# A change to a kernel

A Trainium2 kernel in raw Bass. Each change is traced through the code before it is run; then its result is given, and at the end why.

## The inputs

The reference program's inputs, by name, type and shape:

~~~text
L0_attn_x: float32 [4, 1024, 128]
L0_attn_w_down_q: float32 [64, 128]
L0_attn_w_down_kv: float32 [64, 128]
L0_attn_w_up_q: float32 [1024, 64]
L0_attn_w_up_k: float32 [1024, 64]
L0_attn_w_up_v: float32 [1024, 64]
L0_attn_w_out: float32 [128, 1024]
L0_attn_ln_scale: float32 [128]
L0_attn_ln_bias: float32 [128]
L0_ffn_router_kernel_DE: float32 [128, 8]
L0_ffn_kernel_gating_EDF: float32 [8, 128, 256]
L0_ffn_kernel_up_EDF: float32 [8, 128, 256]
L0_ffn_kernel_down_EFD: float32 [8, 256, 128]
~~~

## The kernel

This version passes the check below. Parts that the changes do not touch are left out, as marked.

~~~python
from contextlib import ExitStack
from itertools import count
import numpy as np
import concourse.bass as bass
from concourse import mybir
F32 = mybir.dt.float32
F32R = mybir.dt.float32r
F16 = mybir.dt.float16
BF16 = mybir.dt.bfloat16
U32 = mybir.dt.uint32
ALU = mybir.AluOpType
ACT = mybir.ActivationFunctionType
AX = mybir.AxisListType.X
P = 128
B, S, D = 4, 1024, 128
H, DH = 16, 64
# ... lines 17 to 21 left out
TILES = S // P
HALF = 512
CHUNKS = S // HALF
PAIRS = H // 2
STEPS = 16
FT = F // P
VW = 130
VLO = VW - DH
WBLOCKS = 5
GROUPS = PAIRS * B
LAST = GROUPS - 1
EXPERT_UNITS = CHUNKS * E
TURNS = EXPERT_UNITS * FT
ROUTE_TURNS = (22, 24, 25, 26, 27, 28, 29, 29)
SPLIT_LAG = 2
DOWN_LAG = 4
HALF_TILES = HALF // P
ROUTE = 17
PROJ = ((1, 0), (1, 1), (0, 0), (0, 1))
SCANS = 2 * TILES
SCORE_BANKS, JOB_BANKS = 3, 3
KEY_TILES = 2 * STEPS
LAG = 3
PROJ_STEPS = (0, 2, 4, 6)
# ... lines 46 to 72 stand in the diff
        if g and s == attn_steps(g)[c]:
            jobs.append((3, ("attn", g - 1, c)))
        if g and s == out_steps(g)[c]:
            jobs.append((3, ("out", g - 1, c)))
    if g % B == 0 and s in (W_TURN_STEP, MIX_STEP):
# ... lines 78 to 87 stand in the diff
FIRST_SIDES = [k for k in range(JOB_BANKS) if k != BANK_OF[("turn", LAST, 1)]]
def low_parts_done(step):
    own = POOL_STEPS if step % STEPS in POOL_STEPS else DVE_STEPS
    return own is POOL_STEPS, len(own) * (step // STEPS) + own.index(step % STEPS) + 1
def program(nc, x, w_pairs, w_out, w_down, ln_scale, ln_bias, router, w_gate, w_up, w_dn,
            rope_cos, rope_sin, identity, expert_rows, expert_ids, out):
    with ExitStack() as ctx:
        def sb(name, shape, dt=F32, where=ctx):
            return where.enter_context(nc.sbuf_tensor(name, shape, dt))
        def sem(name):
            return ctx.enter_context(nc.semaphore(name))
        psum = ctx.enter_context(nc.psum_tensor("psum", [P, 8, HALF], F32))
        score_ps = [psum[:, i] for i in range(SCORE_BANKS)]
        bank = [psum[:, SCORE_BANKS + i] for i in range(JOB_BANKS)]
# ... lines 102 to 109 left out
        first_ps = [bank[k] for k in FIRST_SIDES]
# ... lines 111 to 120 left out
        oacc = sb("oacc", [D, B, S])
# ... lines 122 to 125 left out
        o_now = sb("o_now", [D, S])
# ... lines 127 to 131 left out
        with ExitStack() as phase:
            def sb1(name, shape, dt=F32):
                return sb(name, shape, dt, phase)
            cos_sb = sb1("cos_sb", [P, S])
            sin_sb = sb1("sin_sb", [P, S])
            c_both = [[sb1(f"c_both{i}{b}", [P, S], F16) for b in range(B)] for i in range(2)]
# ... lines 138 to 141 left out
            t_sin = [sb1(f"t_sin{i}", [P, HALF]) for i in range(2)]
            t_swapped = [sb1(f"t_swapped{i}", [P, HALF]) for i in range(2)]
            rot = [sb1(f"rot{i}", [P, S]) for i in range(2)]
            qk_hi = [[sb1(f"qk_hi{p}{i}", [P, S], F16) for i in range(2)] for p in range(2)]
            qk_lo = [[sb1(f"qk_lo{p}{i}", [P, S], F16) for i in range(2)] for p in range(2)]
            q_both, k_twice = [[], []], [[], []]
            for i in range(2):
                for h in range(2):
                    q_both[i].append(sb1(f"q_both{i}{h}", [P, S], F16))
                    k_twice[i].append(sb1(f"k_twice{i}{h}", [P, S], F16))
# ... lines 152 to 156 left out
            q_max = [sb1(f"q_max{h}", [DH + 1, S], F16) for h in range(2)]
            k_ones = [sb1(f"k_ones{h}", [DH + 1, S], F16) for h in range(2)]
            max_all = [sb1(f"max_all{h}", [P, TILES]) for h in range(2)]
            max_turned = [sb1(f"max_turned{h}", [TILES, P], F16) for h in range(2)]
            probs = [sb1(f"probs{i}", [P, 2, HALF]) for i in range(4)]
            probs_lo = [sb1(f"probs_lo{i}", [P, 2, HALF], F16) for i in range(4)]
            o_rden = [sb1(f"o_rden{i}", [P, 4]) for i in range(2)]
            attn = sb1("attn", [P, TILES, P])
            o_part = [sb1(f"o_part{c}", [D, HALF]) for c in range(CHUNKS)]
            aT_hi = sb1("aT_hi", [P, S], F16)
            aT_lo = sb1("aT_lo", [P, S], F16)
            wo_raw = sb1("wo_raw", [P, D])
            wo_hi = sb1("wo_hi", [P, D], F16)
# ... lines 170 to 176 stand in the diff
            n_front = [probs[0][:].rearrange("p a (t d) -> p (a t) d", d=D), attn[:]]
            hT = probs[1][:].rearrange("p a n -> p (a n)")
            c_hi = probs[2][:].rearrange("p a n -> p (a n)").bitcast(F16)[:, 0:S]
            c_lo = probs[3][:].rearrange("p a n -> p (a n)").bitcast(F16)[:, 0:S]
            var_y = sb1("var_y", [P, B * TILES])
            rstd_y = sb1("rstd_y", [P, B * TILES])
            sdev_y = sb1("sdev_y", [P, B * TILES])
            shift_y = sb1("shift_y", [P, B * TILES])
        stage = [raw_two[:, k % 2 * E * F:(k % 2 + 1) * E * F] for k in range(3)]
        router_sb = sb("router_sb", [D, E])
# ... lines 187 to 215 left out
        zT = sb("zT", [D, S])
        zT_hi = sb("zT_hi", [D, S], F32R)
        zT_lo = sb("zT_lo", [D, S], F32R)
# ... lines 219 to 226 left out
        wT = sb("wT", [2 * E, S], F32R)
        act_sb = [sb(f"act_sb{i}", [P, HALF]) for i in range(2)]
        wrow_sb = [sb(f"wrow_sb{i}", [P, HALF]) for i in range(2)]
        actw_sb = [sb(f"actw_sb{i}", [P, HALF]) for i in range(2)]
        fuse = [sb(f"fuse{i}", [P, HALF]) for i in range(4)]
        f_hi = [sb(f"f_hi{i}", [P, HALF], F32R) for i in range(4)]
        f_lo = [sb(f"f_lo{i}", [P, HALF], F32R) for i in range(4)]
        dT = sb("dT", [D, HALF])
        consts_in, tables_in, eps_set, fills_done = sem("consts_in"), sem("tables_in"), sem("eps_set"), sem("fills_done")
        x_in = [sem(f"x_in{b}") for b in range(B)]
        x_first, x_rest = sem("x_first"), sem("x_rest")
        ln_stats, ln_moments, ln_sdev, ln_rstd = sem("ln_stats"), sem("ln_moments"), sem("ln_sdev"), sem("ln_rstd")
        ln_steps, y_sdev, ln_y_inverse = sem("ln_steps"), sem("y_sdev"), sem("ln_y_inverse")
        n_turned, h_done = sem("n_turned"), sem("h_done")
        c_ready, c_hi_done, c_lo_done, c_in = sem("c_ready"), sem("c_hi_done"), sem("c_lo_done"), sem("c_in")
        shift_done, n_ready = sem("shift_done"), [sem(f"n_ready{b}") for b in range(B)]
        rows_ready, cv_hi_done, cv_done = sem("rows_ready"), sem("cv_hi_done"), sem("cv_done")
        raw_in, w_hi_done, w_done = sem("raw_in"), sem("w_hi_done"), sem("w_done")
        wo_in, w_turned_ready, wv_done, mix_ready = sem("wo_in"), sem("w_turned_ready"), sem("wv_done"), sem("mix_ready")
        wo_hi_done, wo_done = sem("wo_hi_done"), sem("wo_done")
        proj_ready, proj_taken = sem("proj_ready"), sem("proj_taken")
        swap_in = [sem("swap_in0"), sem("swap_in1")]
        diff_ready, base_ready, ahead_done, scan_done = (
            sem("diff_ready"), sem("base_ready"), sem("ahead_done"), sem("scan_done"))
        turn_ready, turn_taken, k_diff_done = sem("turn_ready"), sem("turn_taken"), sem("k_diff_done")
        out_ready, attn_taken, aT_hi_done = sem("out_ready"), sem("attn_taken"), sem("aT_hi_done")
# ... lines 253 to 259 stand in the diff
        lo_dve, lo_pool = sem("lo_dve"), sem("lo_pool")
        pv_done, o_recip, o_done = sem("pv_done"), sem("o_recip"), sem("o_done")
        o_moved, o_turned, y_done, res_done, x1_done = (
            sem("o_moved"), sem("o_turned"), sem("y_done"), sem("res_done"), sem("x1_done"))
        econsts_in, rows_loaded, rows_done = sem("econsts_in"), sem("rows_loaded"), sem("rows_done")
        stage_in = [sem(f"stage_in{i}") for i in range(3)]
        stage_hi, stage_lo, down_lo = sem("stage_hi"), sem("stage_lo"), sem("down_lo")
        st_done, mv_done, dev_done, inv_done = (
            [sem(f"{name}{k}") for k in range(3)] for name in ("st_done", "mv_done", "dev_done", "inv_done"))
        n1_done, z_done, nf_done = sem("n1_done"), sem("z_done"), sem("nf_done")
        z_turned, z_copied, z_hi_done, z_lo_done = sem("z_turned"), sem("z_copied"), sem("z_hi_done"), sem("z_lo_done")
        logits_ready, route_dve, route_act = sem("logits_ready"), sem("route_dve"), sem("route_act")
        w_turned, wT_done = sem("w_turned"), sem("wT_done")
        gate_ready, wrow_ready, up_ready, down_done = (
            sem("gate_ready"), sem("wrow_ready"), sem("up_ready"), sem("down_done"))
        act_done, wrow_done, actw_done = sem("act_done"), sem("wrow_done"), sem("actw_done")
        fuse_done, f_hi_done, f_lo_done = sem("fuse_done"), sem("f_hi_done"), sem("f_lo_done")
        dT_done, d_turned, d_taken, result_done, stored = (
            sem("dT_done"), sem("d_turned"), sem("d_taken"), sem("result_done"), sem("stored"))
# ... lines 279 to 281 left out
        FRONT_TILES = [slice(0, TILES), slice(TILES, B * TILES)]
# ... lines 283 to 291 left out
        def _(sp):
            sp.dma_start(batch_of(x_front, 0), in_dram(x, 0)).then_inc(x_in[0], 16)
            for dst, src in first_consts:
                sp.dma_start(dst[:], src).then_inc(consts_in, 16)
            def load_blocks(pair):
                sp.dma_start(w_raw[:], w_pairs[bass.ds(pair, 1)].rearrange("a p c n -> p (a c) n")).then_inc(raw_in, 16)
            def load_output(pair):
                sp.dma_start(wo_raw[:], w_out[bass.ds(pair, 1)].rearrange("a p n -> (a p) n")).then_inc(wo_in, 16)
            load_blocks(0)
            load_output(0)
            for dst, src in tables:
                sp.dma_start(dst[:], src).then_inc(tables_in, 16)
            for b in range(1, B):
                sp.dma_start(batch_of(x_front, b), in_dram(x, b)).then_inc(x_in[b], 16)
            def put_latents(b):
                for part, (src, done) in enumerate(((c_hi, c_hi_done), (c_lo, c_lo_done))):
                    sp.wait_ge(done, b + 1)
                    for i in range(2):
                        sp.dma_start(c_both[i][b][part * DH:(part + 1) * DH, :],
                                     src[i * DH:(i + 1) * DH, :]).then_inc(c_in, 16)
            def swap_rows(n, j):
                sp.wait_ge(proj_taken, 4 * n + (j + 1))
                if n or j >= 2:
                    sp.wait_ge(rope_sum, 4 * n + (j - 1))
                for odd in range(2):
# ... lines 317 to 328 stand in the diff
                sp.wait_ge(qk_lo_done, 2 * n + 2)
                if n >= 2:
                    sp.wait_ge(scores_ready, KEY_TILES * (n - 1))
                put(q_both[par][h][0:DH, :], qk_hi[par][0], h, both_in[h])
                put(k_twice[par][h][0:DH, :], qk_hi[par][1], h, both_in[h])
                put(k_twice[par][h][DH:P, :], qk_hi[par][1], h, both_in[h])
                put(q_both[par][h][DH:P, :], qk_lo[par][0], h, both_in[h])
            def put_score(n, h):
                if n:
                    sp.wait_ge(scores_ready, n * KEY_TILES - (KEY_TILES // 2) * (1 - h))
                put(q_max[h][0:DH, :], qk_hi[n % 2][0], h, score_in[h])
                put(k_ones[h][0:DH, :], qk_lo[n % 2][1], h, score_in[h])
            def put_rows(n, h):
                sp.wait_ge(turn_taken, 2 * n + (h + 1))
                sp.dma_start(q_max[h][DH:DH + 1, :], max_turned[h][:]).then_inc(rows_put[h], 16)
            put_latents(0)
            for j in range(4):
# ... lines 346 to 361 stand in the diff
            for n in range(2):
                sp.dma_start(stage[n], experts[n][0]).then_inc(stage_in[n], 16)
            for g in range(LAST):
                if g:
# ... lines 366 to 373 stand in the diff
                put_both(g + 1, 1)
                if g < LAST - 1:
                    swap_rows(g + 2, 2)
# ... lines 377 to 391 stand in the diff
                sp.dma_start(dst[:], src).then_inc(econsts_in, 16)
            sp.wait_ge(stage_lo, 1)
            sp.dma_start(stage[2], experts[2][0]).then_inc(stage_in[2], 16)
            sp.wait_ge(scores_ready, KEY_TILES * LAST + KEY_TILES // 2 + 1)
            for b in range(1, B):
                sp.dma_start(batch_of(x_all, b), in_dram(x, b)).then_inc(x_rest, 16)
            sp.wait_ge(scores_ready, KEY_TILES * PAIRS * B)
            sp.dma_start(rows_in[:], expert_rows).then_inc(rows_loaded, 16)
            for b in range(B):
                sp.wait_ge(result_done, b + 1)
                sp.dma_start(in_dram(out, b), batch_of(x_all, b)).then_inc(stored, 16)
            sp.wait_ge(stored, 16 * B)
        @block.tensor
        def _(pe):
            def free(before):
                if before is None:
                    return
                kind, n, at = before
                if kind == "proj":
                    pe.wait_ge(proj_taken, 4 * n + (at + 1))
                elif kind == "diff":
                    pe.wait_ge(ahead_done, SCANS * n + (at + 1))
                elif kind == "base":
                    pe.wait_ge(scan_done, SCANS * n + (at + 1))
                elif kind == "turn":
                    pe.wait_ge(turn_taken, 2 * n + (at + 1))
                elif kind == "attn":
                    pe.wait_ge(attn_taken, 2 * n + (at + 1))
                elif kind == "out":
                    pe.wait_ge(out_copied, 2 * n + (at + 1))
                elif kind == "wturn":
                    pe.wait_ge(wv_done, n + 1)
                else:
                    pe.wait_ge(wo_done, n + 1)
            def project(n, j, bank):
                a, t = PROJ[j]
                if j == 0 and n % B == 0:
                    pe.wait_ge(w_done, n // B + 1)
                for w in (w_hi, w_lo):
                    mm = pe.matmul(bank, w[:, a, :], c_both[a][n % B][:, t * HALF:(t + 1) * HALF],
# ... lines 432 to 451 stand in the diff
                pe.transpose(bank[:, 0:P], w_raw[:, 4, :], ident[:]).then_inc(w_turned_ready, 1)
            def mix_output(pair, bank):
                pe.wait_ge(wv_done, pair + 1)
                pe.wait_ge(wo_in, 16 * pair + 16)
                pe.matmul(bank[:, 0:D], wv_turned[:], wo_raw[:], start=True, stop=True).then_inc(mix_ready, 1)
            def turn_attention(m, bank, c):
                pe.wait_ge(o_done, m * 4 + (3 + c))
                for t in range(HALF // P):
                    mm = pe.transpose(bank[:, t * P:(t + 1) * P], attn[:, c * (HALF // P) + t, :], ident[:])
                mm.then_inc(out_ready, 1)
            def project_out(m, bank, c):
# ... lines 463 to 465 left out
                for k, (w, a) in enumerate(((wo_hi, aT_hi), (wo_lo, aT_hi), (wo_hi, aT_lo))):
                    mm = pe.matmul(bank, w[:], a[:, c * HALF:(c + 1) * HALF], start=k == 0, stop=k == 2)
                mm.then_inc(out_ready, 1)
            def score(g, s, i, first):
                par, h, qh, kp = g % 2, s // 8, s % 8 // 4, s % 4
                tile = 2 * s + i
                at = tile % SCORE_BANKS
                if tile >= SCORE_BANKS:
                    pe.wait_ge(probs_done, g * KEY_TILES + (tile - SCORE_BANKS + 1))
                elif not first:
                    pe.wait_ge(probs_done, g * KEY_TILES - ((KEY_TILES - 1 - at) % SCORE_BANKS))
# ... lines 477 to 481 left out
                pe.matmul(score_ps[at], k_twice[par][h][:, k0:k0 + P],
                          q_both[par][h][:, qh * HALF:(qh + 1) * HALF], start=True, stop=False)
                mm = pe.matmul(score_ps[at], k_ones[h][:, k0:k0 + P],
                               q_max[h][:, qh * HALF:(qh + 1) * HALF], start=False, stop=True)
                mm.then_inc(scores_ready, 1)
            def values(g, s, i, first):
                t = s % STEPS
# ... lines 489 to 496 left out
                for q in range(4):
# ... lines 498 to 501 left out
                    pe.matmul(acc[:, 0:DH], high[:, q * P:(q + 1) * P, 1], v[:, VLO:VW], start=False, stop=False,
# ... lines 503 to 507 left out
            def run(job):
                kind, n, at = job
                dst = bank[BANK_OF[job]]
                free(BEFORE[job])
                if kind == "proj":
                    project(n, at, dst)
                elif kind in ("diff", "base"):
                    scan(kind, n, at, dst)
                elif kind == "turn":
                    turn_maxima(n, at, dst)
                elif kind == "attn":
                    turn_attention(n, dst, at)
                elif kind == "out":
                    project_out(n, dst, at)
                elif kind == "wturn":
# ... lines 523 to 525 left out
            def attend(g, beside=None):
                for s in range(STEPS):
                    jobs = jobs_in(g, s)
                    for k in range(4):
# ... lines 530 to 533 left out
                        for place, job in jobs:
                            if place == k:
                                run(job)
                    if beside:
                        beside(s)
            def turn_tokens(side, src, at, signal, banks=side_ps):
                for t in range(HALF_TILES):
                    mm = pe.transpose(banks[side][:, t * P:(t + 1) * P], src(at * HALF_TILES + t), ident[:])
# ... lines 542 to 561 left out
            def hidden(dst, w_hi, w_lo, e, ft, c):
                f0 = e * F + ft * P
                for k, (w, z) in enumerate(((w_hi, zT_hi), (w_lo, zT_hi), (w_hi, zT_lo))):
                    mm = pe.matmul(dst, w[:, f0:f0 + P], z[:, c * HALF:(c + 1) * HALF], start=k == 0, stop=k == 2)
# ... lines 566 to 578 left out
            def spread_weights(b, u, first):
# ... lines 580 to 584 left out
                pe.matmul(wrow_ps, rows_r[:, e * P:(e + 1) * P], wT[:, c * HALF:(c + 1) * HALF],
# ... lines 586 to 640 left out
            def first_input(s):
# ... lines 642 to 647 left out
                if s == INPUT_TURN:
                    pe.wait_ge(out_copied, 2 * LAST)
# ... lines 650 to 663 left out
            def latents(b):
# ... lines 665 to 667 left out
                for c in range(CHUNKS):
                    mm = pe.matmul(latent_ps[:, c, :], wd_sb[:], hT[:, c * HALF:(c + 1) * HALF], start=True, stop=True)
# ... lines 670 to 672 left out
                for t in range(TILES):
                    mm = pe.matmul(rows_ps[:, t * DH:(t + 1) * DH], hT[:, t * P:(t + 1) * P], wd_sb[:, DH:P],
                                   start=True, stop=True)
                mm.then_inc(rows_ready, 1)
            pe.wait_ge(consts_in, 16 * len(first_consts))
            turn_batch(0)
            latents(0)
            pe.wait_ge(c_in, 64)
            for job in FRONT_PROJ[0]:
                run(job)
            turn_batch(1)
            latents(1)
            for job in FRONT_SCANS[0]:
# ... lines 686 to 699 stand in the diff
            pe.wait_ge(c_in, 64 * B)
            pe.wait_ge(fills_done, FILLS)
            for g in range(LAST):
                attend(g)
            attend(LAST, first_input)
            for s in range(STEPS, STEPS + LAG):
                for i in range(2):
                    values(LAST, s - LAG, i, False)
            turn_routing(0)
            for c in range(CHUNKS):
                turn_attention(LAST, last_ps[c], c)
            for c in range(CHUNKS):
                project_out(LAST, last_ps[CHUNKS + c], c)
# ... lines 713 to 723 left out
        def _(act):
# ... lines 725 to 727 left out
            def part_heads(pair):
                act.wait_ge(w_turned_ready, pair + 1)
                src = bank[BANK_OF[("wturn", pair, 0)]]
                for h in range(2):
                    rows = slice(h * DH, (h + 1) * DH)
                    last = act.activation(wv_turned[rows, rows], src[rows, rows], ACT.Copy)
                last.then_inc(wv_done, 1)
            def split_output(pair):
                act.wait_ge(mix_ready, pair + 1)
                act.activation(wo_hi[:], bank[BANK_OF[("mix", pair, 0)]][:, 0:D], ACT.Copy).then_inc(wo_hi_done, 1)
# ... lines 738 to 743 left out
            def normalise_batch(b):
                act.wait_ge(shift_done, 1)
                act.wait_ge(n_turned, b - 1)
                for t in range(TILES):
                    at = b * TILES + t
                    last = act.activation(n_front[1 - b % 2][:, t, :], x_front[:, at, :], ACT.Identity, scale=rstd_y[:, at:at + 1],
                                          bias=shift_y[:, at:at + 1])
# ... lines 751 to 755 left out
                act.activation(hT, flat(turn_ps), ACT.Identity, scale=scale_sb[:], bias=bias_sb[:]).then_inc(h_done, 1)
            def split_latents(b):
                act.wait_ge(c_ready, b + 1)
                if b:
                    act.wait_ge(c_in, 64 * b)
                act.activation(c_hi, flat(latent_ps), ACT.Copy).then_inc(c_hi_done, 1)
            def split_rows(b):
                act.wait_ge(rows_ready, b + 1)
                act.activation(cv[b][:, :, 0:DH], rows_ps.rearrange("p (t d) -> p t d", d=DH), ACT.Copy).then_inc(cv_hi_done, 1)
            def split_rotated(n, j):
                a, t = PROJ[j]
# ... lines 767 to 774 stand in the diff
            def look_ahead(n, m):
                act.wait_ge(diff_ready, SCANS * n + (m + 1))
                if n or m >= 2:
                    act.wait_ge(scan_done, SCANS * n + (m - 1))
                act.activation(ahead[m % 2], bank[BANK_OF[("diff", n, m)]], ACT.Relu).then_inc(ahead_done, 1)
            def split_attention(m, c, src=None):
                act.wait_ge(out_ready, 4 * m + (c + 1))
                act.activation(aT_hi[:, c * HALF:(c + 1) * HALF], bank[BANK_OF[("attn", m, c)]] if src is None else src, ACT.Copy).then_inc(aT_hi_done, 1)
            def copy_projected(m, c, src=None):
                act.wait_ge(out_ready, 4 * m + (c + 3))
                act.activation(o_part[c][:], bank[BANK_OF[("out", m, c)]] if src is None else src, ACT.Copy).then_inc(out_copied, 1)
# ... lines 786 to 793 left out
            def copy_input(n, c):
                act.wait_ge(z_turned, CHUNKS * n + (c + 1))
                act.activation(zT[:, c * HALF:(c + 1) * HALF], sides(n)[c], ACT.Copy).then_inc(z_copied, 1)
            def split_input(n, c):
                cols = slice(c * HALF, (c + 1) * HALF)
# ... lines 799 to 806 left out
            def copy_routing(n, c):
                act.wait_ge(w_turned, CHUNKS * n + (c + 1))
                act.activation(wT[:, c * HALF:(c + 1) * HALF], sides(n)[1 - c][0:2 * E, :], ACT.Copy).then_inc(wT_done, 1)
# ... lines 810 to 883 left out
                if s == INPUT_NORM:
                    deviations(1, 0)
                if s == INPUT_TURN + 1:
                    for c in range(CHUNKS):
                        copy_input(0, c)
                    split_input(0, 0)
                if s == INPUT_TURN + 3:
                    router_exp(0)
                if s == INPUT_TURN + 4:
                    chosen_exp(0)
# ... lines 894 to 901 stand in the diff
                            split_attention(g - 1, c)
                        if g and s == out_steps(g)[c]:
                            copy_projected(g - 1, c)
                    if g < LAST - 1 and s in HIGH_STEPS:
                        split_rotated(g + 2, HIGH_STEPS.index(s))
                    if g % B == 0 and s == W_TURN_STEP:
                        part_heads(g // B)
                    if g % B == 0 and s == MIX_STEP:
                        split_output(g // B)
                    if g % B == 1 and g // B < PAIRS - 1 and s == WEIGHTS_STEP:
# ... lines 912 to 930 left out
            for m in range(4):
                look_ahead(0, m)
            scale_batch(2)
            normalise_batch(3)
            split_latents(2)
            split_rows(2)
            for m in range(4, TILES):
                look_ahead(0, m)
            scale_batch(3)
            for j in range(4):
                split_rotated(1, j)
            split_latents(3)
# ... lines 943 to 948 stand in the diff
            attend(LAST, first_input)
            split_expert_weights(2)
            for c in range(CHUNKS):
                copy_routing(0, c)
            for c in range(CHUNKS):
                split_attention(LAST, c, last_ps[c])
            for c in range(CHUNKS):
                copy_projected(LAST, c, last_ps[CHUNKS + c])
            expert_turns(0, True, True)
            for i in range(B - 2):
                expert_turns(i + 1, False, True)
# ... lines 960 to 967 left out
        def _(dve):
# ... lines 969 to 972 left out
            def split_output(pair):
                dve.wait_ge(wo_hi_done, pair + 1)
                dve.tensor_tensor(wo_lo[:], bank[BANK_OF[("mix", pair, 0)]][:, 0:D], wo_hi[:], ALU.subtract).then_inc(wo_done, 1)
            spares = count()
            def standing():
                at = next(spares) % 16
                dve.memset(spare[:, at:at + 1], 0.0)
# ... lines 980 to 1010 left out
            def split_rows(b):
                dve.wait_ge(cv_hi_done, b + 1)
                dve.tensor_tensor(cv[b][:, :, VLO:VW], rows_ps.rearrange("p (t d) -> p t d", d=DH), cv[b][:, :, 0:DH],
                                  ALU.subtract).then_inc(cv_done, 1)
            def rotate(n, j):
                a, t = PROJ[j]
                cols = slice(t * HALF, (t + 1) * HALF)
                src = bank[BANK_OF[("proj", n, j)]]
                dve.wait_ge(proj_ready, 4 * n + (j + 1))
                if n and t == 0:
                    dve.wait_ge(qk_lo_done, 2 * n - a)
                dve.tensor_tensor(rot[a][:, cols], src, cos_sb[:, cols], ALU.mult)
                if n or j >= 2:
                    dve.wait_ge(swap_in[j % 2], 32 * (2 * n + j // 2))
                dve.tensor_tensor(t_sin[j % 2][:], src, sin_sb[:, cols], ALU.mult).then_inc(proj_taken, 1)
            def key_difference(n):
# ... lines 1027 to 1033 stand in the diff
                    dve.wait_ge(scan_done, SCANS * n + (m - 1))
                dve.tensor_tensor_reduce(scan_out[m % 2], bank[BANK_OF[("base", n, m)]], ahead[m % 2], 1.0, LOWEST,
                                         ALU.add, ALU.max, max_all[a][:, t:t + 1]).then_inc(scan_done, 1)
            def take_maxima(n, a):
                dve.wait_ge(turn_ready, 2 * n + (a + 1))
                if n:
                    dve.wait_ge(rows_put[a], 16 * n)
                dve.tensor_scalar(max_turned[a][:], bank[BANK_OF[("turn", n, a)]][0:TILES, 0:P], -1.0, None,
                                  ALU.mult).then_inc(turn_taken, 1)
            def split_attention(m, c, src=None):
                cols = slice(c * HALF, (c + 1) * HALF)
                dve.wait_ge(aT_hi_done, CHUNKS * m + (c + 1))
                dve.tensor_tensor(aT_lo[:, cols], bank[BANK_OF[("attn", m, c)]] if src is None else src, aT_hi[:, cols], ALU.subtract).then_inc(attn_taken, 1)
# ... lines 1047 to 1052 left out
            def lagged(g, s, finishes):
                if (s >= 1 or finishes) and s <= STEPS and (s - 1) % STEPS in DVE_STEPS:
# ... lines 1055 to 1057 left out
            def normalise_values(g, half):
                h, qh = half % 4 // 2, half % 2
                acc = outacc[:, half % 2, 0:4 * VLO].rearrange("p (q n) -> p q n", n=VLO)
                dve.wait_ge(pv_done, g * STEPS + 4 * half + 4)
                dve.reciprocal(o_rden[half % 2][:], acc[:, :, DH]).then_inc(o_recip, 1)
                dve.wait_ge(o_recip, g * 4 + (half + 1))
                dve.tensor_tensor(attn[:, qh * 4:(qh + 1) * 4, h * DH:(h + 1) * DH], acc[:, :, 0:DH],
                                  o_rden[half % 2][:].unsqueeze(2).to_broadcast([P, 4, DH]),
# ... lines 1066 to 1071 left out
            def add_residual(n, c):
                tiles = slice(c * HALF_TILES, (c + 1) * HALF_TILES)
# ... lines 1074 to 1112 left out
            def low_input(n, c):
                cols = slice(c * HALF, (c + 1) * HALF)
# ... lines 1115 to 1118 left out
            def route(n, part):
# ... lines 1120 to 1122 left out
                if part == 0:
# ... lines 1124 to 1127 left out
                elif part == 1:
# ... lines 1129 to 1131 left out
                elif part == 2:
# ... lines 1133 to 1137 left out
                elif part == 3:
# ... lines 1139 to 1143 left out
                elif part == 4:
# ... lines 1145 to 1147 left out
                elif part == 5:
# ... lines 1149 to 1151 left out
                elif part == 6:
# ... lines 1153 to 1167 left out
            def expert_turns(b, first, front):
                n = b + 1
                for v in range(TURNS):
# ... lines 1171 to 1177 left out
                    if front:
# ... lines 1179 to 1207 left out
                        for part in range(len(ROUTE_TURNS)):
                            if v == ROUTE_TURNS[part]:
                                route(n, part)
# ... lines 1211 to 1234 left out
            def first_input(s):
                if s == 0:
                    dve.wait_ge(out_added, 2 * (LAST - 2))
# ... lines 1238 to 1262 left out
                if s == INPUT_NORM + 1:
                    inverses(1, 0)
                    for half in range(CHUNKS):
                        normalise_input(0, half)
                if s == INPUT_TURN + 2:
                    low_input(0, 0)
                if s == INPUT_TURN + 3:
                    route(0, 0)
                if s == INPUT_TURN + 4:
                    for part in range(1, 4):
                        route(0, part)
# ... lines 1274 to 1285 stand in the diff
                    if g < LAST - 1 and s in PROJ_STEPS:
                        rotate(g + 2, PROJ_STEPS.index(s))
                    if g < LAST - 1 and s == DIFF_STEP:
                        key_difference(g + 2)
                    if g % B == 0 and s == MIX_STEP:
                        split_output(g // B)
                    if g % B == 1 and g // B < PAIRS - 1 and s == WEIGHTS_STEP:
                        split_weights(g // B + 1)
                    if beside:
                        beside(s)
# ... lines 1296 to 1310 left out
            dve.wait_ge(tables_in, 16 * len(tables))
            for j in range(4):
                rotate(0, j)
                if j == 1:
                    key_difference(0)
            split_latents(1)
            split_rows(1)
            for m in range(4):
                scan(0, m)
            split_latents(2)
# ... lines 1321 to 1327 stand in the diff
                    key_difference(1)
            split_latents(3)
# ... lines 1330 to 1336 stand in the diff
            for s in (STEPS, STEPS + 3):
                if s > STEPS:
                    for part in range(4, len(ROUTE_TURNS)):
                        route(0, part)
                    dve.wait_ge(rows_loaded, 16)
                    dve.tensor_copy(rows_r[:], rows_in[:]).then_inc(rows_done, 1)
                lagged(LAST, s, True)
            for c in range(CHUNKS):
                split_attention(LAST, c, last_ps[c])
            dve.wait_ge(x_rest, 16 * (B - 1))
# ... lines 1347 to 1360 left out
        def _(pool):
            def rope_add(n, j):
                a, t = PROJ[j]
                pool.wait_ge(swap_in[j % 2], 32 * (2 * n + j // 2 + 1))
                part = rot[a][:, t * HALF:(t + 1) * HALF]
                pool.tensor_tensor(part, part, t_swapped[j % 2][:], ALU.subtract).then_inc(rope_sum, 1)
            def low_rotated(n, a):
                par = n % 2
                pool.wait_ge(qk_hi_done, 4 * n + (4 - 2 * a))
                pool.tensor_tensor(qk_lo[par][a][:], rot[a][:], qk_hi[par][a][:], ALU.subtract).then_inc(qk_lo_done, 1)
# ... lines 1371 to 1376 left out
            def add_projected(m, b, c):
                total = oacc[:, b, c * HALF:(c + 1) * HALF]
                pool.wait_ge(out_copied, 2 * m + (c + 1))
                pool.tensor_tensor(total, total, o_part[c][:], ALU.add).then_inc(out_added, 1)
            def attend(g):
                for s in range(STEPS):
                    if s - 1 in POOL_STEPS:
                        low(g, s - 1)
                    elif s == 0 and g:
                        low(g - 1, STEPS - 1)
                    for c in range(CHUNKS):
                        if g and s == ADD_STEPS[c]:
                            add_projected(g - 1, (g - 1) % B, c)
                    if g < LAST - 1:
                        if s in ROPE_STEPS:
                            rope_add(g + 2, ROPE_STEPS.index(s))
# ... lines 1393 to 1400 stand in the diff
            assert len(fills) == FILLS
            for k, (where, value) in enumerate(fills):
                if k:
                    pool.wait_ge(fills_done, k)
                pool.memset(where, value).then_inc(fills_done, 1)
            for j in range(4):
                rope_add(0, j)
            low_rotated(0, 1)
            low_rotated(0, 0)
            for j in range(4):
# ... lines 1411 to 1415 left out
            low(LAST, STEPS - 1)
# ... lines 1417 to 1419 left out
            for c in range(CHUNKS):
                add_projected(LAST, B - 1, c)
# ... lines 1422 to 1442 left out
def rope_tables():
    inv_freq = 1.0 / ROPE_BASE ** (np.arange(0, DH, 2, dtype=np.float32) / DH)
    angles = np.outer(np.arange(S, dtype=np.float32), inv_freq)
# ... lines 1446 to 1448 left out
    sin = np.stack([-sin, sin], axis=-1).reshape(S, DH)
    return (np.ascontiguousarray(np.tile(cos, (1, 2)).T.astype(np.float32)),
            np.ascontiguousarray(np.tile(sin, (1, 2)).T.astype(np.float32)))
def kernel(**inputs):
# ... lines 1453 to 1458 left out
    def swapped(w):
        return w.reshape(H * DH // 2, 2, DH)[:, ::-1].reshape(H * DH, DH)
# ... lines 1461 to 1482 left out
    for name, value in arrays.items():
        fed[f"{name}_dram"] = np.ascontiguousarray(value)
        args[name] = nc.dram_tensor(f"{name}_dram", value.shape, _mybir.dt.from_np(value.dtype), kind="ExternalInput").ap()
    out = nc.dram_tensor("out_dram", (B, S, D), _mybir.dt.float32, kind="ExternalOutput").ap()
# ... lines 1487 to 1489 left out
~~~

## The check

Each version is built for the chip and then run in the instruction-level simulator with its race detector on. The run must end, and the outputs must be finite and agree with the reference within bounds. A version can fail by a data race, a semaphore race, a deadlock, NaN or inf, wrong values, a read of memory that it has not written, or a refusal by the build. The simulator fills memory that was never written with NaN and refuses most reads of bytes that still belong to an earlier tile.

## Change 1, to the kernel above

~~~diff
--- before.py
+++ after.py
@@ -46,27 +46,30 @@
 ROPE_STEPS = (3, 5, 7, 9)
 HIGH_STEPS = (4, 6, 8, 10)
 DIFF_STEP = 8
+SCAN_AHEAD = 4
 LOW_ROTATED_STEPS = (11, 13)
 ATTN_STEPS, OUT_STEPS, ADD_STEPS = (1, 5), (7, 9), (10, 14)
 LAST_ATTN_STEPS, LAST_OUT_STEPS = (6, 6), (8, 8)
-TURN_STEPS = (9, 1)
+TURN_STEP = 13
 W_TURN_STEP, MIX_STEP, WEIGHTS_STEP = 10, 12, 9
 DVE_STEPS = (2, 4, 6, 8, 10, 12)
 POOL_STEPS = tuple(s for s in range(STEPS) if s not in DVE_STEPS)
 OUTPUT_NORM, INPUT_NORM, INPUT_TURN = 5, 9, 11
-FILLS = 16
+FILLS = 12
 def attn_steps(g):
     return LAST_ATTN_STEPS if g == LAST else ATTN_STEPS
 def out_steps(g):
     return LAST_OUT_STEPS if g == LAST else OUT_STEPS
+def scans_in(g, s):
+    at = s // 2 * 2 + SCAN_AHEAD
+    n, m = g + 1 + at // STEPS, at % STEPS
+    return [(n, m)] if n <= LAST else []
 def jobs_in(g, s):
     jobs = []
-    if g < LAST:
-        jobs += [(0, ("diff", g + 1, s)), (2, ("base", g + 1, s))]
-        if s == TURN_STEPS[0]:
-            jobs.append((1, ("turn", g + 1, 0)))
-    if g and s == TURN_STEPS[1]:
-        jobs.append((1, ("turn", g, 1)))
+    for n, m in scans_in(g, s):
+        jobs += [(0 if s % 2 == 0 else 2, ("diff" if s % 2 == 0 else "base", n, m + a)) for a in range(2)]
+    if g < LAST and s == TURN_STEP:
+        jobs += [(1, ("turn", g + 1, a)) for a in range(2)]
     if g < LAST - 1 and s in PROJ_STEPS:
         jobs.append((3, ("proj", g + 2, PROJ_STEPS.index(s))))
     for c in range(CHUNKS):
@@ -78,10 +81,11 @@
         jobs.append((3, ("wturn" if s == W_TURN_STEP else "mix", g // B, 0)))
     return sorted(jobs, key=lambda job: job[0])
 FRONT_PROJ = [[("proj", n, j) for j in range(4)] for n in range(2)]
-FRONT_SCANS = [[(kind, 0, m) for m in range(4 * part, 4 * part + 4) for kind in ("diff", "base")] for part in range(4)]
+FRONT_SCANS = [[(kind, n, m + a) for m in range(first, first + 4, 2) for kind in ("diff", "base") for a in range(2)]
+               for n, first in ((0, 0), (0, 4), (0, 8), (0, 12), (1, 0))]
 FRONT_TURNS = [("turn", 0, a) for a in range(2)]
-IN_ORDER = (FRONT_PROJ[0] + FRONT_SCANS[0] + FRONT_SCANS[1] + FRONT_TURNS[:1] + FRONT_PROJ[1]
-            + FRONT_SCANS[2] + FRONT_SCANS[3] + FRONT_TURNS[1:]
+IN_ORDER = (FRONT_PROJ[0] + FRONT_SCANS[0] + FRONT_SCANS[1] + FRONT_PROJ[1]
+            + FRONT_SCANS[2] + FRONT_SCANS[3] + FRONT_TURNS + FRONT_SCANS[4]
             + [job for g in range(GROUPS) for s in range(STEPS) for _, job in jobs_in(g, s)])
 BANK_OF = {job: k % JOB_BANKS for k, job in enumerate(IN_ORDER)}
 BEFORE = {job: IN_ORDER[k - JOB_BANKS] if k >= JOB_BANKS else None for k, job in enumerate(IN_ORDER)}
@@ -170,7 +174,6 @@
             wo_lo = sb1("wo_lo", [P, D], F16)
             scan_space = x_all[:].rearrange("p t d -> p (t d)")
             scan_half = scan_space.bitcast(F16)
-            q_lone = [[scan_half[:, (2 * p + h) * S:(2 * p + h + 1) * S] for h in range(2)] for p in range(2)]
             k_diff = [scan_half[:, 4 * S + p * HALF:4 * S + (p + 1) * HALF] for p in range(2)]
             scan_out = [scan_half[:, 5 * S + i * HALF:5 * S + (i + 1) * HALF] for i in range(2)]
             ahead = [scan_space[:, 3 * S + i * HALF:3 * S + (i + 1) * HALF] for i in range(2)]
@@ -253,7 +256,6 @@
         out_copied, out_added = sem("out_copied"), sem("out_added")
         rope_sum, qk_hi_done, qk_lo_done = sem("rope_sum"), sem("qk_hi_done"), sem("qk_lo_done")
         both_in = [sem("both_in0"), sem("both_in1")]
-        lone_in = [sem("lone_in0"), sem("lone_in1")]
         score_in = [sem("score_in0"), sem("score_in1")]
         rows_put = [sem("rows_put0"), sem("rows_put1")]
         scores_ready, probs_done = sem("scores_ready"), sem("probs_done")
@@ -317,12 +319,6 @@
                     sp.dma_start(t_swapped[j % 2][odd:P:2, :], t_sin[j % 2][1 - odd:P:2, :]).then_inc(swap_in[j % 2], 16)
             def put(dst, src, h, signal):
                 sp.dma_start(dst, src[h * DH:(h + 1) * DH, :]).then_inc(signal, 16)
-            def put_lone(n):
-                sp.wait_ge(qk_hi_done, 4 * n + 4)
-                if n >= 2:
-                    sp.wait_ge(base_ready, SCANS * (n - 1))
-                for h in range(2):
-                    put(q_lone[n % 2][h][h * DH:(h + 1) * DH, :], qk_hi[n % 2][0], h, lone_in[h])
             def put_both(n, h):
                 par = n % 2
                 sp.wait_ge(qk_hi_done, 4 * n + 4)
@@ -346,16 +342,14 @@
                 swap_rows(0, j)
             put_latents(1)
             sp.wait_ge(fills_done, FILLS)
-            put_lone(0)
             for h in range(2):
                 put_both(0, h)
                 put_score(0, h)
             put_latents(2)
-            put_rows(0, 0)
             for j in range(4):
                 swap_rows(1, j)
             put_latents(3)
-            put_lone(1)
+            put_rows(0, 0)
             put_rows(0, 1)
             for b in range(B):
                 sp.wait_ge(n_ready[b], 1)
@@ -366,8 +360,6 @@
                     put_score(g, 1)
                 if g < LAST - 1:
                     swap_rows(g + 2, 0)
-                if g:
-                    put_rows(g, 1)
                 put_both(g + 1, 0)
                 if g < LAST - 1:
                     swap_rows(g + 2, 1)
@@ -377,15 +369,13 @@
                     swap_rows(g + 2, 3)
                 put_score(g + 1, 0)
                 put_rows(g + 1, 0)
-                if g < LAST - 1:
-                    put_lone(g + 2)
+                put_rows(g + 1, 1)
                 if g % B == 0 and g // B < PAIRS - 1:
                     sp.wait_ge(w_turned_ready, g // B + 1)
                     load_blocks(g // B + 1)
                     sp.wait_ge(mix_ready, g // B + 1)
                     load_output(g // B + 1)
             put_score(LAST, 1)
-            put_rows(LAST, 1)
             sp.wait_ge(pv_done, STEPS * LAST)
             sp.dma_start(batch_of(x_all, 0), in_dram(x, 0)).then_inc(x_first, 16)
             for dst, src in expert_consts:
@@ -432,20 +422,18 @@
                                    start=w is w_hi, stop=w is w_lo)
                 mm.then_inc(proj_ready, 1)
             def scan(kind, n, m, bank):
-                a, t = m // TILES, m % TILES
+                t, a = m // 2, m % 2
+                rows = slice(a * DH, (a + 1) * DH)
                 if kind == "diff":
-                    if t == 0:
-                        pe.wait_ge(lone_in[a], 16 * n + 16)
                     if m == 0:
+                        pe.wait_ge(qk_hi_done, 4 * n + 4)
                         pe.wait_ge(k_diff_done, n + 1)
-                    keys, done = k_diff[n % 2], diff_ready
+                    keys, done = k_diff[n % 2][rows, :], diff_ready
                 else:
-                    if m == 0:
-                        pe.wait_ge(qk_hi_done, 4 * n + 2)
-                    keys, done = qk_hi[n % 2][1][:, HALF:S], base_ready
-                pe.matmul(bank, q_lone[n % 2][a][:, t * P:(t + 1) * P], keys, start=True, stop=True).then_inc(done, 1)
+                    keys, done = qk_hi[n % 2][1][rows, HALF:S], base_ready
+                pe.matmul(bank, qk_hi[n % 2][0][rows, t * P:(t + 1) * P], keys, start=True, stop=True).then_inc(done, 1)
             def turn_maxima(n, a, bank):
-                pe.wait_ge(scan_done, SCANS * n + TILES * (a + 1))
+                pe.wait_ge(scan_done, SCANS * n + SCANS - 1 + a)
                 pe.transpose(bank[0:TILES, 0:P], max_all[a][:], ident[:]).then_inc(turn_ready, 1)
             def turn_values_weight(pair, bank):
                 pe.wait_ge(raw_in, 16 * pair + 16)
@@ -686,14 +674,14 @@
                 run(job)
             turn_batch(2)
             latents(2)
-            for job in FRONT_SCANS[1] + FRONT_TURNS[:1]:
+            for job in FRONT_SCANS[1]:
                 run(job)
             pe.wait_ge(c_in, 128)
             for job in FRONT_PROJ[1]:
                 run(job)
             turn_batch(3)
             latents(3)
-            for job in FRONT_SCANS[2] + FRONT_SCANS[3] + FRONT_TURNS[1:]:
+            for job in FRONT_SCANS[2] + FRONT_SCANS[3] + FRONT_TURNS + FRONT_SCANS[4]:
                 run(job)
             pe.wait_ge(cv_done, B)
             pe.wait_ge(c_lo_done, B)
@@ -767,8 +755,8 @@
                 cols = slice(t * HALF, (t + 1) * HALF)
                 act.wait_ge(rope_sum, 4 * n + (j + 1))
                 if n >= 2 and t == 0:
+                    act.wait_ge(base_ready, SCANS * (n - 1))
                     for h in range(2):
-                        act.wait_ge(lone_in[h], 16 * (n - 1))
                         act.wait_ge(both_in[h], 64 * (n - 1))
                         act.wait_ge(score_in[h], 32 * (n - 1))
                 act.activation(qk_hi[n % 2][a][:, cols], rot[a][:, cols], ACT.Copy).then_inc(qk_hi_done, 1)
@@ -894,8 +882,8 @@
             def attend(g, beside=None):
                 for s in range(STEPS):
                     exponent(g, s, 0)
-                    if g < LAST:
-                        look_ahead(g + 1, s)
+                    for n, m in scans_in(g, s):
+                        look_ahead(n, m + s % 2)
                     exponent(g, s, 1)
                     for c in range(CHUNKS):
                         if g and s == attn_steps(g)[c]:
@@ -943,6 +931,8 @@
             split_rows(3)
             for m in range(TILES, SCANS):
                 look_ahead(0, m)
+            for m in range(SCAN_AHEAD):
+                look_ahead(1, m)
             act.wait_ge(c_in, 64 * B)
             for g in range(LAST):
                 attend(g)
@@ -1027,7 +1017,7 @@
                 dve.wait_ge(rope_sum, 4 * n + 2)
                 dve.tensor_tensor(k_diff[n % 2], rot[1][:, 0:HALF], rot[1][:, HALF:S], ALU.subtract).then_inc(k_diff_done, 1)
             def scan(n, m):
-                a, t = m // TILES, m % TILES
+                t, a = m // 2, m % 2
                 dve.wait_ge(base_ready, SCANS * n + (m + 1))
                 dve.wait_ge(ahead_done, SCANS * n + (m + 1))
                 if n or m >= 2:
@@ -1274,12 +1264,13 @@
             def attend(g, beside=None):
                 for s in range(STEPS):
                     lagged(g, s, g > 0)
-                    if g and s == TURN_STEPS[1]:
-                        take_maxima(g, 1)
-                    if g < LAST:
-                        scan(g + 1, s)
-                        if s == TURN_STEPS[0]:
-                            take_maxima(g + 1, 0)
+                    for n, m in scans_in(g, s):
+                        if s % 2:
+                            for a in range(2):
+                                scan(n, m + a)
+                    if g < LAST and s == TURN_STEP:
+                        for a in range(2):
+                            take_maxima(g + 1, a)
                     for c in range(CHUNKS):
                         if g and s == attn_steps(g)[c]:
                             split_attention(g - 1, c)
@@ -1321,7 +1312,6 @@
             split_rows(2)
             for m in range(4, TILES):
                 scan(0, m)
-            take_maxima(0, 0)
             for j in range(4):
                 rotate(1, j)
                 if j == 1:
@@ -1330,7 +1320,10 @@
             split_rows(3)
             for m in range(TILES, SCANS):
                 scan(0, m)
-            take_maxima(0, 1)
+            for a in range(2):
+                take_maxima(0, a)
+            for m in range(SCAN_AHEAD):
+                scan(1, m)
             for g in range(LAST):
                 attend(g)
             attend(LAST, first_input)
@@ -1393,8 +1386,7 @@
                         for a in (1, 0):
                             if s == LOW_ROTATED_STEPS[1 - a]:
                                 low_rotated(g + 2, a)
-            fills = [(q_lone[p][h][(1 - h) * DH:(2 - h) * DH, :], 0.0) for p in range(2) for h in range(2)]
-            fills += [(k_ones[h][DH:DH + 1, :], 1.0) for h in range(2)]
+            fills = [(k_ones[h][DH:DH + 1, :], 1.0) for h in range(2)]
             fills += [(wv_turned[:], 0.0)]
             fills += [(cv[b][:, :, DH + k:DH + k + 1], 1.0 - k) for b in range(B) for k in range(2)]
             fills += [(oacc[:].rearrange("p b n -> p (b n)"), 0.0)]
~~~

### Trace

1. Hunks in order.
- Constants: `SCAN_AHEAD = 4`, `TURN_STEP = 13`, `FILLS = 12`. `scans_in` is new, and `jobs_in` pairs the diff and base jobs and puts both turns at step 13. This alters `IN_ORDER`, and through it `BANK_OF` and `BEFORE` over three job banks.
- Front lists: pairs of scans, both turns after scan 15 of group 0, then scans 0 to 3 of group 1.
- `q_lone`, `lone_in` and `put_lone` go away.
- SP: both `put_rows(g + 1, ·)` calls sit at the end of group g's loop body.
- PE: `scan` reads 64-row slices of `qk_hi` and `k_diff` with `t, a = m // 2, m % 2`. The `turn_maxima` wait changes.
- ACT: `split_rotated` waits on `base_ready`. `look_ahead` follows `scans_in`.
- DVE: scans go in pairs at odd steps, then both `take_maxima`.
- Pool: the `q_lone` fills are removed.

2. Fills count: 2 (`k_ones`) + 1 (`wv_turned`) + 8 (`cv`) + 1 (`oacc`) = 12. It equals `FILLS`, so the assert holds.

3. Does `scans_in` cover each scan once?
- Steps 0,1 give at = 4, m = 4 of n = g+1. Steps 10,11 give m = 14.
- Steps 12,13 give at = 16, so n = g+2, m = 0. Steps 14,15 give m = 2.
- The front supplies scans 0 to 15 of group 0 and 0 to 3 of group 1. For g = LAST-1, step 12 gives n = LAST+1, which is dropped.
- Coverage is complete. ACT takes `m + s % 2`: m at the even step, m+1 at the odd one. DVE takes both at the odd step.

4. Are the new matmul operands legal, and who writes them?
- Stationary `qk_hi[n % 2][0][rows, ...]` is [64, 128] and moving is [64, 512]. Both start at partition 0 or 64, and the output is one 2 KiB bank. `rows` cuts out head a in both.
- `pe.wait_ge(qk_hi_done, 4 * n + 4)` at diff m = 0 covers all four ACT pieces. `k_diff_done` covers the difference. Base 0 follows diff 0 on PE.
- The Trainium skill's PSUM page says two TensorE writes from different row tiles into one bank collide if they are in flight together. Scans a = 0 and a = 1 are adjacent jobs, so `k % JOB_BANKS` gives them different banks, and a reuse three jobs later waits for the reader. No collision follows.

5. Is `qk_hi` kept until its readers finish? `split_rotated(n, 0)` now waits `base_ready >= SCANS * (n - 1)`, which is all bases of group n-2. Those were all issued by step 11 of group n-3 (for n = 2, in the front). ACT itself has already passed `diff_ready` for them in `look_ahead`. `k_diff` is rewritten by DVE after its own scans of n-2, each of which waited on `ahead_done`. Both are covered.

6. `turn_maxima`: a = 0 waits 16n+15 and a = 1 waits 16n+16. Scan m = 14 is the last of a = 0, m = 15 the last of a = 1. These counts are right.

7. Front bank chain. Does any job wait on a reader that stands behind it?
- Scans run d0 d1 b0 b1 d2 d3. b1 waits for d0's ACT read, d2 for d1's, and d3 for DVE scan 0. None of these needs a later job.
- Around the turns: T0 T1 d0 d1 b0 b1. d1 waits for `turn_taken` of T0. DVE runs both `take_maxima(0, a)` before `scan(1, m)`, so the chain moves.

8. Group 0, steps 0 to 12.
- Step 0: d4 d5 proj0. Step 1: b4 b5, waiting for the reads of d4 and d5. Step 2: d6 waits for proj0, taken by DVE `rotate` at step 0.
- Step 8: d12 d13. Step 9: b12 b13. Step 10: d14 d15 wturn. Step 11: b14 b15.
- Step 12: diffs (2,0) and (2,1) at place 0, mix at place 3. The needed `qk_hi_done` 12 comes from ACT's step 10. Progress holds this far.

9. Group 0, step 13. `scans_in(0, 13)` gives (2, 0).
- `jobs_in` adds base (2,0) and base (2,1) at place 2, and turn (1,0) and turn (1,1) at place 1. Sorted: T0, T1, b0, b1.
- With step 12 in front: d0, d1, mix, T0, T1, b0, b1. `BEFORE` is three back, so b0 follows mix, and b1 = ("base", 2, 1) follows T0 = ("turn", 1, 0).
- PE in `run(b1)` calls `free`, which does `pe.wait_ge(turn_taken, 2 * n + (at + 1))` with n = 1, at = 0, so it needs 3. The front left `turn_taken` at 2.

10. Who raises `turn_taken` to 3? Only `take_maxima(1, 0)` on DVE. DVE's step 13 body runs the loop over `scans_in` first, `scan(2, 0)` and then `scan(2, 1)`, and only after that the `if g < LAST and s == TURN_STEP` block.
- `scan(2, 0)` waits `base_ready >= 33`, which b0 supplies.
- `scan(2, 1)` waits `base_ready >= 34`, which only b1 supplies.
- PE holds b1 until `turn_taken` reaches 3, and DVE holds `take_maxima` until b1 is done. Each waits on the other.

11. Can anything break this cycle? The count 34 has no other source: 16 bases of group 0, 16 of group 1, then b0 and b1. PE issues b1 only after `free(BEFORE[job])`. DVE is one in-order stream. The omitted lines of PE `attend` precede a loop that selects by `place == k`, so T0 stays before b1, and the bank map follows the same list. The mix job shifts b0's predecessor but not b1's: T0, T1, b0, b1 are always consecutive. The cycle is the same on every schedule.

12. SP: `put_rows(g + 1, 1)` writes row 64 of `q_max[1]` after only `turn_taken >= 2(g+1)+2`. `put_score(g + 1, 0)` ahead of it waits only for half of group g's scores. The scores of steps 14 and 15 with h = 1 read that row and stand behind the turn on PE. Nothing orders the overwrite after them, since the wait for all 32 scores is in `put_score(g + 1, 1)`, which comes later. This is a real data race in the code, but the first such DMA needs `turn_taken` 4, and the count stops at 2.

13. `take_maxima` waits `rows_put[a] >= 16 * n`. For n = 1, SP's `put_rows(0, ·)` in the front supply it, so no further trouble comes from there.

14. Weighing: two faults stand. The unordered row overwrite would be reported once reached, but it needs a count that the cycle in steps 9 and 10 prevents. The PE/DVE cycle at group 0, step 13 is certain and comes first. The forecast is a hang: PE waiting on `turn_taken` 3 for its third-back bank, DVE waiting on `base_ready` 34.

Verdict before the run: it deadlocks (chance of passing: 3 in 100).

### Result

The version deadlocked.

~~~text
DeadlockException: Deadlock detected!
simulate(): machine quiescent with 53 timeline(s) still parked — deadlock:
  core 0 I-177: parked on SemWait { wait: SyncWait { sync_type: semaphore, id: 149, ant_name: Some("turn_taken"), wait_mode: sem_ge_imm, wait_value: Some(3), wait_reg: None }, receive_overhead_ns: 0 }
  core 0 I-2059: parked on SemWait { wait: SyncWait { sync_type: semaphore, id: 149, ant_name: Some("turn_taken"), wait_mode: sem_ge_imm, wait_value: Some(3), wait_reg: None }, receive_overhead_ns: 29 }
~~~

## Trying a fix

Steps 9 to 11 found this: the parked `turn_taken` wait with `wait_value: Some(3)` is PE's wait before base (2, 1), while DVE's `scan(2, 1)` stands ahead of `take_maxima(1, 0)`. The maxima must go first. Step 12's early `put_rows(g + 1, 1)` needs mending too.

~~~diff
--- before.py
+++ after.py
@@ -359,4 +359,5 @@
                 if g:
                     put_score(g, 1)
+                    put_rows(g, 1)
                 if g < LAST - 1:
                     swap_rows(g + 2, 0)
@@ -370,5 +371,4 @@
                 put_score(g + 1, 0)
                 put_rows(g + 1, 0)
-                put_rows(g + 1, 1)
                 if g % B == 0 and g // B < PAIRS - 1:
                     sp.wait_ge(w_turned_ready, g // B + 1)
@@ -377,4 +377,5 @@
                     load_output(g // B + 1)
             put_score(LAST, 1)
+            put_rows(LAST, 1)
             sp.wait_ge(pv_done, STEPS * LAST)
             sp.dma_start(batch_of(x_all, 0), in_dram(x, 0)).then_inc(x_first, 16)
@@ -1265,11 +1266,11 @@
                 for s in range(STEPS):
                     lagged(g, s, g > 0)
+                    if g < LAST and s == TURN_STEP:
+                        for a in range(2):
+                            take_maxima(g + 1, a)
                     for n, m in scans_in(g, s):
                         if s % 2:
                             for a in range(2):
                                 scan(n, m + a)
-                    if g < LAST and s == TURN_STEP:
-                        for a in range(2):
-                            take_maxima(g + 1, a)
                     for c in range(CHUNKS):
                         if g and s == attn_steps(g)[c]:
~~~

Both turns need only scans finished at step 11 and banks that earlier readers free, so `turn_taken` reaches 3 and 4 before base (2, 1) is needed. The turns are also read before `scan(2, 0)` rewrites `max_all`. Each second row DMA now follows the wait for all 32 scores of the group before, and `rows_put` keeps its counts. The remaining risk is a fault in left-out lines, such as the placing of scores within PE's step. Chance of passing: 85 in 100.

The patched version passed the check.

The pass confirms that the cycle is gone and that no second fault stops this version, which was not run on a chip. The patch cures the deadlock: the scans are still grouped, but those of step 13 now stand behind both turns on DVE. It gives up the second row put at the end of the same SP body. No run tested that hunk alone. The message names no engine and shows two parked waits. One is likely `put_rows(1, 0)` on SP, a victim.

## Why change 1 failed

A job takes over the bank of the job `JOB_BANKS` places ahead in `IN_ORDER`, so that job's reader must not stand behind the waiting job's own reader on one engine. `BEFORE` and `free` set this rule.

In the first kernel DVE also scanned before it took maxima at step 9. There the step held one diff, a turn, one base and, from group 1 on, an `out` job, so the job three behind the turn belonged to a later step. A chip would hang too, because the cycle is made of semaphore waits in the program.

The trace in hindsight. The forecast was right. Steps 9 and 10 decided it, and they hold on a recount, as do the 12 fills. Step 11 partly rested on left-out lines of PE `attend`, and the printed `place == k` loop carries it. Step 12's row overwrite was never reached in the failing version, and no run shows it. In the patched version `put_rows(g, 1)` and `put_rows(LAST, 1)` follow `put_score(·, 1)`, whose wait covers all 32 scores of the group before.

The trace did not look at `max_all`. No fault lies there. In the failing version `scan(2, 0)` writes column 0 of `max_all[0]` before any wait on `turn_ready`, but its `base_ready` wait for 33 is met only by base (2, 0). PE issues that matmul after both turns, and matmuls complete in program order, so the write comes after the transpose has read. In the patched version the `turn_ready` wait in `take_maxima` also orders the two.

To carry over. When jobs that rotate over a few PSUM banks are grouped or reordered, write out one step's list, look as many jobs back as there are banks, and check that the reader awaited there does not itself stand, in its engine's order, behind a wait that only the waiting job or a later one can meet.
